# A change to a kernel

A Trainium2 kernel in raw Bass. Each change is traced through the code before it is run; then its result is given, and at the end why.

## The reference

~~~python
import numpy as np
import jax
import jax.numpy as jnp
def _softmax(x, axis=-1):
    return jax.nn.softmax(x, axis=axis)
def _gelu(x):
    return jax.nn.gelu(x, approximate=True)
def _silu(x):
    return jax.nn.silu(x)
def _sigmoid(x):
    return jax.nn.sigmoid(x)
def _layernorm(x, axis=-1, eps=1e-05):
    m = jnp.mean(x, axis=axis, keepdims=True)
    v = jnp.var(x, axis=axis, keepdims=True)
    return (x - m) / jnp.sqrt(v + eps)
def _scatter_add(tgt, idx, src, axis=0):
    return tgt.at[idx].add(src)
def _segment_sum(src, seg, n):
    return jax.ops.segment_sum(src, seg, n)
kernel_name = 'mk_rec_standalone_d1_rec_r8_cf7125'
def setup_inputs(seed: int=0):
    np.random.seed(seed)
    _w = jnp.asarray
    def _rec_inputs():
        import jax
        import jax.numpy as jnp
        _rk = jax.random.key(seed)
        r_x = -0.000292821 + 1.00034 * jax.random.normal(jax.random.fold_in(_rk, 1), (2048, 32, 64), jnp.float32)
        return r_x
    r_x = _rec_inputs()
    def _L0_rec_setup():
        import itertools
        import jax, jax.numpy as jnp
        import numpy as np
        N_DIM = 32
        EMB = 64
        PAIRS = np.array(list(itertools.combinations(range(N_DIM), 2)))
        IDX_I = jnp.asarray(PAIRS[:, 0])
        IDX_J = jnp.asarray(PAIRS[:, 1])
        key = jax.random.key(seed)
        k1, k2 = jax.random.split(key)
        x = jax.random.normal(k1, (256, N_DIM, EMB), dtype=jnp.float32)
        W = jax.random.normal(k2, (len(PAIRS), EMB, EMB), dtype=jnp.float32) * (1.0 / np.sqrt(EMB))
        return {'x': x, 'W': W}
    _L0_rec_all = _L0_rec_setup()
    _L0_rec_in = {k: v for k, v in _L0_rec_all.items() if k in ('W',)}
    del _L0_rec_all
    return {'r_x': r_x, 'L0_rec_W': _L0_rec_in['W']}
def reference(r_x, L0_rec_W):
    import jax
    import jax.numpy as jnp
    def _L0_rec_ref(x, W):
        import itertools
        import jax, jax.numpy as jnp
        import numpy as np
        N_DIM = 32
        EMB = 64
        PAIRS = np.array(list(itertools.combinations(range(N_DIM), 2)))
        IDX_I = jnp.asarray(PAIRS[:, 0])
        IDX_J = jnp.asarray(PAIRS[:, 1])
        xi = x[:, IDX_I]
        xj = x[:, IDX_J]
        out = jnp.einsum('bpe,pfe->bpf', xi, W) * xj
        return out
    y = _L0_rec_ref(r_x, L0_rec_W)
    return y
_drawn_inputs = setup_inputs
def setup_inputs(seed=0):
    import zlib
    import numpy as np
    out = dict(_drawn_inputs(seed))
    spreads = {}
    factors = {}
    for name, (base, spread) in spreads.items():
        noise = np.random.default_rng([zlib.crc32(name.encode()), seed]).standard_normal(out[name].shape)
        drawn = base * np.exp(spread * noise) if base else spread * noise
        out[name] = jnp.asarray(drawn.astype(out[name].dtype))
    for name, factor in factors.items():
        out[name] = (out[name] * factor).astype(out[name].dtype)
    return out
~~~

## The kernel

This version passes the check below.

~~~python
from contextlib import ExitStack
import concourse.bass as bass
from concourse import mybir
F32 = mybir.dt.float32
F32R = mybir.dt.float32r
ALU = mybir.AluOpType
P = 128
N = 32
E = 64
H = E
M = N // 2
PAIRS = N * (N - 1) // 2
BANK = 512 // E
STEP = 2 * BANK
PSLOTS = 3
CHUNKS = 16
CHUNK = PAIRS // CHUNKS
RING = 4
LOOP = RING * CHUNK
BLOCK = 16
BLOCKS = PAIRS // BLOCK
WBUFS = 3
GROUP = 4
GROUPS = N // GROUP
LEFTS = 8
AHEAD = 3
def first_pair(i):
    return i * (2 * N - i - 1) // 2
def plan():
    runs = []
    for i in range(N - 1):
        a, end = first_pair(i), first_pair(i + 1)
        while a < end:
            b = min(end, (a // LOOP + 1) * LOOP)
            parts = -(-(b - a) // STEP)
            size = -(-(b - a) // parts)
            b = min(b, a + size)
            runs.append((i, i + 1 + a - first_pair(i), b - a, a))
            a = b
    steps = []
    for k, r in enumerate(runs):
        rest = len(runs) - k
        joins = steps and sum(q[2] for q in steps[-1]) + r[2] <= STEP and r[3] % LOOP
        if joins and r[2] < BANK and len(steps) + rest > NSTEP:
            steps[-1].append(r)
        else:
            steps.append([r])
    return steps
NSTEP = 45
STEPS = plan()
assert len(STEPS) == NSTEP and NSTEP % PSLOTS == 0 and STEP * 4 > LOOP // 4
STEP_OF = [k for k, s in enumerate(STEPS) for r in s for _ in range(r[2])]
COUPLE_END = [STEP_OF[first_pair(2 * m + 2) - 1 if m < M - 1 else PAIRS - 1] for m in range(M)]
COUPLE_START = [STEP_OF[first_pair(2 * m)] for m in range(M)]
def flip_plan():
    plan, at = {}, -1
    for m in list(range(4, M)) + list(range(M, M + 4)):
        at += 2 if m < LEFTS else 1
        if m >= LEFTS:
            at = max(at, COUPLE_END[m - LEFTS] + 1)
        assert at < (NSTEP if m >= M else COUPLE_START[m] - 1)
        plan[at] = (m % M, m >= M)
    return plan
FLIPS = flip_plan()
def fields_kernel(nc, x, w, out):
    TILES = x.shape[0] // P
    assert TILES % 2 == 0 and TILES >= 4
    x_rows = x.rearrange("b n e -> b (n e)")
    out_rows = out.rearrange("b p f -> b (p f)")
    w_blocks = w.rearrange("k e n -> (k e) n")
    with ExitStack() as ctx:
        def sb(name, shape, dt=F32):
            return ctx.enter_context(nc.sbuf_tensor(name, shape, dt))
        def sem(name):
            return ctx.enter_context(nc.semaphore(name))
        w_parts = sb("w_parts", [P, PAIRS * E], F32R)
        w_raw = [sb(f"w_raw{k}", [P, BLOCK * E]) for k in range(WBUFS)]
        x_sb = [sb(f"x_sb{k}", [P, N * E]) for k in range(2)]
        x_high = [sb(f"x_high{k}", [P, GROUP * 2 * E], F32R) for k in range(2)]
        x_low = [sb(f"x_low{k}", [P, GROUP * 2 * E]) for k in range(2)]
        left = sb("left", [P, LEFTS, 4, P], F32R)
        staging = sb("staging", [P, LOOP * E])
        ident = sb("ident", [P, P])
        products = [ctx.enter_context(nc.psum_tensor(f"products{k}", [P, STEP * E], F32)) for k in range(PSLOTS)]
        flip_bank = [ctx.enter_context(nc.psum_tensor(f"flip_bank{k}", [P, 4, P], F32)) for k in range(2)]
        first_w_in = [sem(f"first_w_in{k}") for k in range(WBUFS)]
        w_in = [sem(f"w_in{k}") for k in range(WBUFS)]
        w_high_set = sem("w_high_set")
        w_low_set = sem("w_low_set")
        x0_in = [sem(f"x0_in{k}") for k in range(2)]
        x_in = [sem(f"x_in{k}") for k in range(2)]
        ones_set = sem("ones_set")
        ident_set = sem("ident_set")
        x_high_set = sem("x_high_set")
        x_low_set = sem("x_low_set")
        flipped = sem("flipped")
        left_set = sem("left_set")
        multiplied = sem("multiplied")
        drained = sem("drained")
        stored = [sem(f"stored{k}") for k in range(RING)]
        block = ctx.enter_context(nc.Block())
        def each_tile(eng, tile):
            tile(0, 0, 0, True, False)
            with eng.Fori(0, TILES // 2 - 1) as i:
                tile(2 * i + 1, i, 1, False, False)
                tile(2 * i + 2, i + 1, 0, False, False)
            tile(TILES - 1, TILES // 2 - 1, 1, False, True)
        def blocks_for(k):
            def reach(k):
                r = STEPS[min(k + AHEAD, 2 * k + 1, NSTEP - 1)][-1]
                return -(-(r[3] + r[2]) // BLOCK)
            return range(0 if k == 0 else reach(k - 1), reach(k))
        def raw(n):
            own = slice(0, H) if n % 2 == 0 else slice(H, P)
            other = slice(H, P) if n % 2 == 0 else slice(0, H)
            return w_raw[n // 2 % WBUFS][own, :], own, other
        def load_w(eng, g, arrived):
            n = min(P, BLOCKS * E - g * P)
            eng.dma_start(w_raw[g % WBUFS][0:n, :], w_blocks[g * P:g * P + n, :]).then_inc(arrived[g % WBUFS], 16)
        def cols(n):
            return slice(n * BLOCK * E, (n + 1) * BLOCK * E)
        def fields(buf, g):
            ap = x_sb[buf][:, g * GROUP * E:(g + 1) * GROUP * E]
            return bass.AP(ap.tensor, ap.offset, [list(ap.ap[0]), [E, GROUP], [0, 2], [1, E]])
        def twice(ap):
            return ap.rearrange("b (n d e) -> b n d e", d=2, e=E)
        def wait_x(eng, turn, buf, first):
            if first:
                eng.wait_ge(x0_in[0], 16)
                eng.wait_ge(x0_in[1], 16)
            else:
                eng.wait_ge(x_in[buf], 16 * (turn if buf == 0 else turn + 1))
        @block.sync
        def _(sp):
            part = GROUP * E
            sp.dma_start(x_sb[0][:, 0:part], x_rows[0:P, 0:part]).then_inc(x0_in[0], 16)
            load_w(sp, 0, first_w_in)
            sp.dma_start(x_sb[0][:, part:N * E], x_rows[0:P, part:N * E]).then_inc(x0_in[1], 16)
            for g in range(1, WBUFS):
                load_w(sp, g, first_w_in)
            def tile(t, turn, buf, first, last):
                for c in range(CHUNKS):
                    k = STEP_OF[(c + 1) * CHUNK - 1]
                    sp.wait_ge(drained, t * NSTEP + k + 1)
                    r = c % RING
                    sp.dma_start(out_rows[bass.ds(t * P, P), c * CHUNK * E:(c + 1) * CHUNK * E],
                                 staging[:, r * CHUNK * E:(r + 1) * CHUNK * E]).then_inc(stored[r], 16)
                    if c == 1 and not last:
                        sp.dma_start(x_sb[1 - buf][:, :],
                                     x_rows[bass.ds((t + 1) * P, P), :]).then_inc(x_in[1 - buf], 16)
            each_tile(sp, tile)
            for r in range(RING):
                sp.wait_ge(stored[r], 16 * TILES * (CHUNKS // RING))
        @block.gpsimd
        def _(pool):
            nc.gpsimd.memset(ident[:], 1.0).then_inc(ones_set, 1)
            pool.wait_ge(ones_set, 1)
            nc.gpsimd.affine_select(out=ident[:], in_=ident[:], compare_op=ALU.is_equal, fill=0.0, base=0,
                                    pattern=[[-1, P]], channel_multiplier=1).then_inc(ident_set, 1)
            def low(t, buf, g):
                pool.wait_ge(x_high_set, t * GROUPS + g + 1)
                nc.gpsimd.tensor_tensor(twice(x_low[g % 2][:, :]), fields(buf, g),
                                        twice(x_high[g % 2][:, :].bitcast(F32)), ALU.subtract).then_inc(x_low_set, 1)
            for g in range(4):
                low(0, 0, g)
            def tile(t, turn, buf, first, last):
                for k in range(NSTEP):
                    if first:
                        for n in blocks_for(k):
                            if n % 2 == 1 and n // 2 + WBUFS < -(-BLOCKS // 2):
                                pool.wait_ge(w_low_set, n + 1)
                                load_w(nc.gpsimd, n // 2 + WBUFS, w_in)
                    if k in FLIPS:
                        m, following = FLIPS[k]
                        if m % 2 == 1 and not (following and last):
                            g = m // 2 + 2 + following * GROUPS
                            if g < GROUPS or not last:
                                low(t + g // GROUPS, (buf + g // GROUPS) % 2, g % GROUPS)
            each_tile(pool, tile)
        @block.scalar
        def _(act):
            def high(t, buf, g):
                nc.scalar.copy(twice(x_high[g % 2][:, :]), fields(buf, g)).then_inc(x_high_set, 1)
            def copy_left(t, m):
                act.wait_ge(flipped, t * M + m + 1)
                nc.scalar.copy(left[:, m % LEFTS, :, :], flip_bank[m % 2][:, :, :]).then_inc(left_set, 1)
            def w_high(n):
                g = n // 2
                if g < WBUFS:
                    act.wait_ge(first_w_in[g], 16)
                else:
                    act.wait_ge(w_in[g % WBUFS], 16 * (g // WBUFS))
                src, own, other = raw(n)
                nc.scalar.copy(w_parts[own, cols(n)], src).then_inc(w_high_set, 1)
            act.wait_ge(x0_in[0], 16)
            high(0, 0, 0)
            for n in blocks_for(0):
                w_high(n)
            copy_left(0, 0)
            act.wait_ge(x0_in[1], 16)
            high(0, 0, 1)
            copy_left(0, 1)
            high(0, 0, 2)
            copy_left(0, 2)
            copy_left(0, 3)
            high(0, 0, 3)
            def tile(t, turn, buf, first, last):
                for k in range(NSTEP):
                    if first and k > 0:
                        for n in blocks_for(k):
                            w_high(n)
                    if k not in FLIPS:
                        continue
                    m, following = FLIPS[k]
                    if following and last:
                        continue
                    copy_left(t + following, m)
                    if m % 2 == 1:
                        g = m // 2 + 2
                        if g < GROUPS:
                            high(t + following, (buf + following) % 2, g)
                        elif g >= GROUPS and not last:
                            if g == GROUPS:
                                wait_x(act, (turn + 1) if buf == 1 else turn, 1 - buf, False)
                            high(t + 1, 1 - buf, g - GROUPS)
            each_tile(act, tile)
        @block.tensor
        def _(pe):
            def flip(t, m, begins=False):
                if m % 2 == 0:
                    pe.wait_ge(x_low_set, t * GROUPS + m // 2 + 1)
                if not (begins and m < 2):
                    pe.wait_ge(left_set, t * M + m - 1)
                g = m // 2
                for q in range(4):
                    part = (x_high if q < 2 else x_low)[g % 2]
                    a = (2 * (m % 2) + q % 2) * 2 * E
                    src = part[:, a:a + 2 * E]
                    done = nc.tensor.transpose(flip_bank[m % 2][:, q, :], src.bitcast(F32) if q < 2 else src, ident[:])
                done.then_inc(flipped, 1)
            pe.wait_ge(ident_set, 1)
            for m in range(4):
                flip(0, m, begins=True)
            def tile(t, turn, buf, first, last):
                couple = -1
                for k, runs in enumerate(STEPS):
                    if first:
                        end = runs[-1][3] + runs[-1][2]
                        pe.wait_ge(w_low_set, -(-end // BLOCK))
                    if not first or k >= PSLOTS:
                        pe.wait_ge(drained, t * NSTEP + k - PSLOTS + 1)
                    if runs[-1][0] // 2 > couple:
                        couple = runs[-1][0] // 2
                        pe.wait_ge(left_set, t * M + couple + 1)
                    place = 0
                    for i, j, n, pair in runs:
                        while n > 0:
                            cut = min(n, BANK - place % BANK)
                            for part in range(2):
                                done = nc.tensor.matmul(products[k % PSLOTS][:, place * E:(place + cut) * E],
                                                        left[:, i // 2 % LEFTS, 2 * part + i % 2, :],
                                                        w_parts[:, pair * E:(pair + cut) * E],
                                                        start=(part == 0), stop=(part == 1))
                            place, pair, n = place + cut, pair + cut, n - cut
                    done.then_inc(multiplied, 1)
                    if k in FLIPS:
                        m, following = FLIPS[k]
                        if not (following and last):
                            flip(t + following, m)
            each_tile(pe, tile)
        @block.vector
        def _(dve):
            def tile(t, turn, buf, first, last):
                wait_x(dve, turn, buf, first)
                fresh = 0
                for k, runs in enumerate(STEPS):
                    if first:
                        for n in blocks_for(k):
                            dve.wait_ge(w_high_set, n + 1)
                            src, own, other = raw(n)
                            nc.vector.tensor_tensor(w_parts[other, cols(n)], src,
                                                    w_parts[own, cols(n)].bitcast(F32),
                                                    ALU.subtract).then_inc(w_low_set, 1)
                    end = runs[-1][3] + runs[-1][2]
                    while fresh * CHUNK < end:
                        if not (first and fresh < RING):
                            dve.wait_ge(stored[fresh % RING], 16 * (t * (CHUNKS // RING) + fresh // RING))
                        fresh += 1
                    dve.wait_ge(multiplied, t * NSTEP + k + 1)
                    place = 0
                    for i, j, n, pair in runs:
                        at = pair % LOOP
                        done = nc.vector.tensor_tensor(staging[:, at * E:(at + n) * E],
                                                       products[k % PSLOTS][:, place * E:(place + n) * E],
                                                       x_sb[buf][:, j * E:(j + n) * E], ALU.mult)
                        place += n
                    done.then_inc(drained, 1)
            each_tile(dve, tile)
def kernel(r_x, L0_rec_W):
    import numpy as np
    import concourse.bacc as bacc
    from concourse.bass_utils import run_bass_kernel_spmd
    x = np.ascontiguousarray(r_x)
    w = np.asarray(L0_rec_W).reshape(BLOCKS, BLOCK, E, E).transpose(0, 3, 1, 2)
    w = np.ascontiguousarray(w.reshape(BLOCKS, E, BLOCK * E))
    nc = bacc.Bacc("TRN2", target_bir_lowering=False, num_devices=1)
    x_in = nc.dram_tensor("x", x.shape, F32, kind="ExternalInput")
    w_in = nc.dram_tensor("w", w.shape, F32, kind="ExternalInput")
    out = nc.dram_tensor("out", (x.shape[0], PAIRS, E), F32, kind="ExternalOutput")
    fields_kernel(nc, x_in.ap(), w_in.ap(), out.ap())
    r = run_bass_kernel_spmd(nc, [{"x": x, "w": w}], core_ids=[0])
    return r.results[0]["out"]
~~~

## The check

Each version is built for the chip and then run in the instruction-level simulator with its race detector on. The run must end, and the outputs must be finite and agree with the reference within bounds. A version can fail by a data race, a semaphore race, a deadlock, NaN or inf, wrong values, a read of memory that it has not written, or a refusal by the build. The simulator fills memory that was never written with NaN and refuses most reads of bytes that still belong to an earlier tile.

## Change 1, to the kernel above

~~~diff
--- before.py
+++ after.py
@@ -62,6 +62,8 @@
         plan[at] = (m % M, m >= M)
     return plan
 FLIPS = flip_plan()
+FIRST_FLIPS = {0: (2, False), 1: (3, False), 2: (4, False), **{k: f for k, f in FLIPS.items() if f != (4, False)}}
+assert len(FIRST_FLIPS) == len(FLIPS) + 2
 def fields_kernel(nc, x, w, out):
     TILES = x.shape[0] // P
     assert TILES % 2 == 0 and TILES >= 4
@@ -87,6 +89,8 @@
         w_in = [sem(f"w_in{k}") for k in range(WBUFS)]
         w_high_set = sem("w_high_set")
         w_low_set = sem("w_low_set")
+        w_low_taken = sem("w_low_taken")
+        w_low_copied = sem("w_low_copied")
         x0_in = [sem(f"x0_in{k}") for k in range(2)]
         x_in = [sem(f"x_in{k}") for k in range(2)]
         ones_set = sem("ones_set")
@@ -114,6 +118,14 @@
             own = slice(0, H) if n % 2 == 0 else slice(H, P)
             other = slice(H, P) if n % 2 == 0 else slice(0, H)
             return w_raw[n // 2 % WBUFS][own, :], own, other
+        def lows(n):
+            return n - n // 3, n // 3
+        def by_gpsimd(n):
+            return n % 3 == 2
+        def wait_low(eng, n):
+            eng.wait_ge(w_low_set, lows(n)[0])
+            if lows(n)[1]:
+                eng.wait_ge(w_low_copied, lows(n)[1])
         def load_w(eng, g, arrived):
             n = min(P, BLOCKS * E - g * P)
             eng.dma_start(w_raw[g % WBUFS][0:n, :], w_blocks[g * P:g * P + n, :]).then_inc(arrived[g % WBUFS], 16)
@@ -161,20 +173,34 @@
                 pool.wait_ge(x_high_set, t * GROUPS + g + 1)
                 nc.gpsimd.tensor_tensor(twice(x_low[g % 2][:, :]), fields(buf, g),
                                         twice(x_high[g % 2][:, :].bitcast(F32)), ALU.subtract).then_inc(x_low_set, 1)
-            for g in range(4):
+            for g in range(3):
                 low(0, 0, g)
             def tile(t, turn, buf, first, last):
+                groups, taken = 3, 0
                 for k in range(NSTEP):
                     if first:
                         for n in blocks_for(k):
+                            if by_gpsimd(n):
+                                pool.wait_ge(x_low_set, groups)
+                                if taken:
+                                    pool.wait_ge(w_low_taken, taken)
+                                taken += 1
+                                pool.wait_ge(w_high_set, n + 1)
+                                src, own, other = raw(n)
+                                nc.gpsimd.tensor_tensor(src, src, w_parts[own, cols(n)].bitcast(F32),
+                                                        ALU.subtract).then_inc(w_low_taken, 1)
                             if n % 2 == 1 and n // 2 + WBUFS < -(-BLOCKS // 2):
-                                pool.wait_ge(w_low_set, n + 1)
+                                wait_low(pool, n + 1)
                                 load_w(nc.gpsimd, n // 2 + WBUFS, w_in)
-                    if k in FLIPS:
-                        m, following = FLIPS[k]
+                    flips = FIRST_FLIPS if first else FLIPS
+                    if k in flips:
+                        m, following = flips[k]
                         if m % 2 == 1 and not (following and last):
                             g = m // 2 + 2 + following * GROUPS
                             if g < GROUPS or not last:
+                                if first and taken:
+                                    pool.wait_ge(w_low_taken, taken)
+                                groups += 1
                                 low(t + g // GROUPS, (buf + g // GROUPS) % 2, g % GROUPS)
             each_tile(pool, tile)
         @block.scalar
@@ -192,6 +218,10 @@
                     act.wait_ge(w_in[g % WBUFS], 16 * (g // WBUFS))
                 src, own, other = raw(n)
                 nc.scalar.copy(w_parts[own, cols(n)], src).then_inc(w_high_set, 1)
+            def w_low(n):
+                act.wait_ge(w_low_taken, n // 3 + 1)
+                src, own, other = raw(n)
+                nc.scalar.copy(w_parts[other, cols(n)], src).then_inc(w_low_copied, 1)
             act.wait_ge(x0_in[0], 16)
             high(0, 0, 0)
             for n in blocks_for(0):
@@ -201,17 +231,18 @@
             high(0, 0, 1)
             copy_left(0, 1)
             high(0, 0, 2)
-            copy_left(0, 2)
-            copy_left(0, 3)
-            high(0, 0, 3)
             def tile(t, turn, buf, first, last):
                 for k in range(NSTEP):
-                    if first and k > 0:
-                        for n in blocks_for(k):
+                    if first:
+                        for n in blocks_for(k - 1) if k > 0 else ():
+                            if by_gpsimd(n):
+                                w_low(n)
+                        for n in blocks_for(k) if k > 0 else ():
                             w_high(n)
-                    if k not in FLIPS:
+                    flips = FIRST_FLIPS if first else FLIPS
+                    if k not in flips:
                         continue
-                    m, following = FLIPS[k]
+                    m, following = flips[k]
                     if following and last:
                         continue
                     copy_left(t + following, m)
@@ -229,7 +260,7 @@
             def flip(t, m, begins=False):
                 if m % 2 == 0:
                     pe.wait_ge(x_low_set, t * GROUPS + m // 2 + 1)
-                if not (begins and m < 2):
+                if not begins:
                     pe.wait_ge(left_set, t * M + m - 1)
                 g = m // 2
                 for q in range(4):
@@ -239,14 +270,14 @@
                     done = nc.tensor.transpose(flip_bank[m % 2][:, q, :], src.bitcast(F32) if q < 2 else src, ident[:])
                 done.then_inc(flipped, 1)
             pe.wait_ge(ident_set, 1)
-            for m in range(4):
+            for m in range(2):
                 flip(0, m, begins=True)
             def tile(t, turn, buf, first, last):
                 couple = -1
                 for k, runs in enumerate(STEPS):
                     if first:
                         end = runs[-1][3] + runs[-1][2]
-                        pe.wait_ge(w_low_set, -(-end // BLOCK))
+                        wait_low(pe, -(-end // BLOCK))
                     if not first or k >= PSLOTS:
                         pe.wait_ge(drained, t * NSTEP + k - PSLOTS + 1)
                     if runs[-1][0] // 2 > couple:
@@ -263,8 +294,9 @@
                                                         start=(part == 0), stop=(part == 1))
                             place, pair, n = place + cut, pair + cut, n - cut
                     done.then_inc(multiplied, 1)
-                    if k in FLIPS:
-                        m, following = FLIPS[k]
+                    flips = FIRST_FLIPS if first else FLIPS
+                    if k in flips:
+                        m, following = flips[k]
                         if not (following and last):
                             flip(t + following, m)
             each_tile(pe, tile)
@@ -276,6 +308,8 @@
                 for k, runs in enumerate(STEPS):
                     if first:
                         for n in blocks_for(k):
+                            if by_gpsimd(n):
+                                continue
                             dve.wait_ge(w_high_set, n + 1)
                             src, own, other = raw(n)
                             nc.vector.tensor_tensor(w_parts[other, cols(n)], src,
~~~

### Trace

1. Hunks in order.
- `FIRST_FLIPS`: tile 0 flips couples 2, 3, 4 at steps 0, 1, 2.
- New semaphores `w_low_taken`, `w_low_copied`.
- Helpers `lows`, `by_gpsimd` (n = 2, 5, …, 29), `wait_low`.
- GpSimd: prologue `low` for g = 0..2; in-place subtract on `w_raw`; new waits before `load_w` and `low`.
- ScalarE: `w_low` copies `src` to `w_parts[other, cols(n)]`.
- ScalarE: prologue loses `copy_left(0,2)`, `copy_left(0,3)`, `high(0,0,3)`.
- TensorE: prologue flips 0 and 1 only; `wait_low`; flip map.
- VectorE skips `by_gpsimd` blocks.

2. Flip map. `flip_plan` starts at −1 and adds 2: `FLIPS` holds 1→4, 3→5, 5→6, 7→7, then later couples. Removing `(4, False)` removes key 1, and keys 0, 1, 2 are added: len − 1 + 3 = len + 2, so the assert holds. Tile 0 flips 2, 3, 4, 5 at steps 0, 1, 2, 3, then 6 at 5 and 7 at 7. Couples stay in ascending order, so `flipped`, `left_set`, `x_high_set` and `x_low_set` count as before.

3. Steps and blocks. PAIRS = 496, CHUNK = 31, LOOP = 124, BLOCKS = 31. Runs: i=0 has 31 pairs, 16+15, ends 16, 31; i=1 has 30, ends 46, 61; i=2 has 29, ends 76, 90; i=3 has 28, ends 104, 118; i=4 is cut at 124 (6 pairs; 14+6 > 16, no join), then 21 as 11+10, ends 135, 145. Ends of steps 0..10: 16, 31, 46, 61, 76, 90, 104, 118, 124, 135, 145.
`reach(0)` uses step 1: 2 blocks. `reach(1)` step 3: 61→4. `reach(2)` step 5: 90→6. `reach(3)` step 6: 7. `reach(4)`: 8. `reach(5)`: 124→8. `reach(6)`: 135→9. `reach(7)`: 10.
So `blocks_for`: {0,1}, {2,3}, {4,5}, {6}, {7}, {}, {8}, {9}.

4. Counts. Among blocks 0..n−1, n//3 have index ≡ 2 mod 3, matching `lows(n)`. VectorE alone increments `w_low_set`, ScalarE alone `w_low_copied`, each in block order. Totals 21 and 10 equal `lows(31)`. Does `w_low` reach block 29? It is issued at the step after the block's own; `reach` hits 31 when step k+3 ends past 480, which is before k = 44, so a step k+1 exists. `w_low(n)` waits `n // 3 + 1`, the `taken` value after block n.

5. Can the start deadlock? Queues in tile 0:
- TensorE: flip0, flip1, step 0 (`w_low_set` ≥ 1, `left_set` ≥ 1), flip2 (`x_low_set` ≥ 2, `left_set` ≥ 1), step 1 (2 blocks), flip3 (`left_set` ≥ 2), step 2 (end 46, 3 blocks: `w_low_set` ≥ 2, `w_low_copied` ≥ 1; `left_set` ≥ 2), flip4 (`x_low_set` ≥ 3).
- ScalarE: k=0 `copy_left(2)`; k=1 `w_high` 2, 3, `copy_left(3)`, `high(3)`; k=2 `w_low(2)`, `w_high` 4, 5, `copy_left(4)`; k=3 `w_low(5)`, `w_high(6)`, `copy_left(5)`, `high(4)`.
- GpSimd: low 0..2; k=0 load group 3 after `lows(2)` = (2,0); k=1 subtract 2, then `wait_low(4)` = (3,1), load group 4, low 3; k=2 subtract 5, `wait_low(6)` = (4,2), load group 5.
`w_low(2)` needs subtract 2 (needs `w_high_set` ≥ 3, `x_low_set` ≥ 3) and, ahead of it, `copy_left(3)`, which needs flip3, issued before TensorE step 2. No cycle. `w_low(5)` follows `copy_left(4)`, which needs flip4 after step 2. Subtract 5 follows low 3, which follows `wait_low(4)`, met by `w_low(2)` and VectorE block 3. VectorE k=1 handles block 3 after step 0's product; k=2 handles block 4 after step 1's. TensorE step 3 (4 blocks) needs (3,1) and `drained` ≥ 1. All are reachable.

6. General case. Odd GpSimd block n at step k that also issues a reload: GpSimd stalls until ScalarE step k+1 begins, which needs the `copy_left` of step k where there is one, hence TensorE step k and its flip. An even-m flip needs low m//2, issued by GpSimd two or more flips earlier (at couple m−3), before step k. TensorE step k needs blocks under its own end; `reach(k−1)` covers step k+2 for k ≥ 3, and a GpSimd block needed at step k came from `blocks_for` of at most k−3, copied by k−2. ScalarE `w_high(n)` waits for group n//2, loaded after block 2(g−3)+1, at least five blocks back; a step brings at most two blocks, so the load is issued in an earlier step. Block 11 loads group 8 for block 16, for instance. The chain always points backwards.

7. `x_high`/`x_low` reuse. `high(0,0,2)` overwrites `x_high[0]` after `copy_left(0,1)` waited `flipped` ≥ 2: flips 0 and 1 are complete, and flip0 had waited `x_low_set` ≥ 1, so low 0's read is complete too. `high(3)` overwrites `x_high[1]` after `copy_left(3)` waited `flipped` ≥ 4. Low 3 writes `x_low[1]` after `x_high_set` ≥ 4. `high(4)` follows `copy_left(5)`, `flipped` ≥ 6. Flip2 overwrites `flip_bank[0]` after `left_set` ≥ 1; flip3 bank 1 after ≥ 2. The waits dropped from the prologue return inside the loop through the same functions. Couple 2 is first used at step 8, behind `left_set` ≥ 3.

8. In-place subtract. It reads and writes `w_raw[n//2 % 3][own]`. The DMA fill is ordered through ScalarE's `w_in` wait and `w_high_set` ≥ n+1, which also covers ScalarE's read of `src` and its write of `w_parts[own]`. The neighbouring block uses the other 64 partitions. `w_low` reads `src` after `w_low_taken`. The reload of the buffer waits `wait_low(pool, n + 1)`, covering both blocks of the group: group 1 (blocks 2, 3) needs (3,1), group 2 (4, 5) needs (4,2). For even GpSimd block 8, group 4 reloads at n=9 with `lows(10)` = (7,3), including block 8's copy.

9. Neighbours on GpSimd. The Trainium skill, "GPSIMD Engine Reference", warns that consecutive Pool instructions are not a barrier between cores. Each subtract waits `x_low_set` ≥ `groups` (the number of lows issued: 3, then 4 after couple 3) and `w_low_taken` ≥ `taken`; each low in tile 0 waits `w_low_taken` ≥ `taken`. These are GpSimd's own earlier increments, so they are met. `w_parts[other]` written by `w_low` is read by matmuls only after `wait_low(pe, …)`.

10. Legality. The GpSimd subtract has three SBUF operands on the same partitions `own`, starting at 0 or 64, output float32, no PSUM. `w_low` is a ScalarE copy into float32r, the dtype pairing of `w_high`, but from partitions `own` to `other`: block 2 reads 0–63 and writes 64–127, block 5 the reverse. Each operand carries its own start address with one channel count of 64, per the Trainium skill, "SBUF — State Buffer". Whether the build accepts differing starts on ScalarE, the Trainium skill does not say; this stays open. Values: the residual src − high is the same quantity VectorE forms, placed in the same partitions and columns. No buffer grows.

11. Weighing. No cycle appeared in steps 5 and 6, the counts agree, and every reuse has a wait. The riskiest new access is the reload of `w_raw` over the in-place residual, closed by `wait_low(pool, n + 1)`. What remains possible is a refusal of the partition-shifted ScalarE copy, then a cycle in the later steps not run by number. The version is expected to pass.

Verdict before the run: it passes the check (chance of passing: 80 in 100).

### Result

The version passed the check.

## Why change 1 passed

A near version failed with a data race:

~~~text
RaceCondition: Serialization hazard (Pool instruction with Q7 core 4 reading SBUF partitions 64-79 then Pool instruction with Q7 core 0 reading SBUF partitions 64-79): the earlier instruction is Pool instruction #14 and engine Pool is only synchronized with Pool instructions through #12 when the current instruction issues; two Q7 cores both reading, or both writing, the same 16 SBUF partitions at the same time can corrupt data and hang the Pool engine (seen on trn2 hardware). Make the Pool engine wait for the earlier instruction's completion before it issues the current one.
Earlier instruction:
[cut]
~~~

From that version to this one:

~~~diff
--- before.py
+++ after.py
@@ -177,8 +177,13 @@
                 low(0, 0, g)
             def tile(t, turn, buf, first, last):
+                groups, taken = 3, 0
                 for k in range(NSTEP):
                     if first:
                         for n in blocks_for(k):
                             if by_gpsimd(n):
+                                pool.wait_ge(x_low_set, groups)
+                                if taken:
+                                    pool.wait_ge(w_low_taken, taken)
+                                taken += 1
                                 pool.wait_ge(w_high_set, n + 1)
                                 src, own, other = raw(n)
@@ -194,4 +199,7 @@
                             g = m // 2 + 2 + following * GROUPS
                             if g < GROUPS or not last:
+                                if first and taken:
+                                    pool.wait_ge(w_low_taken, taken)
+                                groups += 1
                                 low(t + g // GROUPS, (buf + g // GROUPS) % 2, g % GROUPS)
             each_tile(pool, tile)
~~~

The weakest place is the new in-place `nc.gpsimd.tensor_tensor(src, src, ...)` beside other Pool instructions. The rule comes from the message: two Q7 cores must not both read, or both write, the same 16 SBUF partitions at once. The Trainium skill, "GPSIMD Engine Reference", states the ground for it: consecutive Pool instructions are no barrier between cores.

Cores are counted from the operand's start partition. `low` spans 128 partitions, so core 4 reads 64–79. An odd block has `own = slice(H, P)`, so core 0 reads 64–79. The tensors differ, but the partitions coincide.

The message names core 4 first and core 0 second. In the loop only `low` puts core 4 on 64–79 and only an odd block's subtract puts core 0 there, so the pair is a `low` followed by such a subtract. The message is cut before it names the instance; the first such pair in program order is `low` for g = 3 followed by the subtract of block 5, the first odd `by_gpsimd` block. Block 2 starts at partition 0, the same mapping as `low`. In the near version the subtract waited only on `w_high_set`, a ScalarE count that says nothing of that `low`.

`pool.wait_ge(x_low_set, groups)` closes it: `groups` is 4 at block 5, so low 3 is complete. The `w_low_taken` wait before `low` closes the reverse order, an odd subtract followed by `low`. The one before each subtract orders two instructions that use opposite halves of the partitions. Their removal alone is not run. In the original kernel the only Pool compute in the loop was `low`, always starting at partition 0. The hazard is real on trn2.

The trace in hindsight. Step 9 decided it: it found the three GpSimd waits and the right count, 3 then 4. It gave only the no-barrier warning as their purpose, and did not see that an odd block's start at partition 64 puts core 0 on partitions that core 4 reads in `low`. Step 11 therefore ranked the `w_raw` reload as riskiest, while the near run failed at the `low`/subtract pair.

Step 5 is false in one wait: TensorE step 2 is i = 1, still couple 0, so it has no `left_set` wait of its own; the couple wait `left_set` ≥ 2 comes at step 4. Step 6's bound of k−3 fails at steps 2 and 3, which need block 2 from `blocks_for(1)`, a case step 5 ran by number. Neither slip changes the verdict.

The result settles both open doubts for the check: the build accepts the partition-shifted ScalarE copy of step 10, and the later steps that step 6 argued without numbers hold no cycle. It settles nothing about the chip.

To carry over. When a change adds a GpSimd compute instruction whose operand starts at another partition than its GpSimd neighbours, count the Q7 cores from each start partition.
